# A change to a kernel

A Trainium2 kernel in Tile. Each change is traced through the code before it is run; then its result is given, and at the end why.

## The inputs

From the reference program:

~~~python
kernel_name = 'mk_macaron_d1_jaxref_r4_f99b67'
~~~

The reference program's inputs, by name, type and shape:

~~~text
L0_attn_x: float32 [4, 1024, 512]
L0_attn_Wq: float32 [512, 512]
L0_attn_bq: float32 [512]
L0_attn_Wk: float32 [128, 512]
L0_attn_bk: float32 [128]
L0_attn_Wv: float32 [128, 512]
L0_attn_bv: float32 [128]
L0_attn_Wo: float32 [512, 512]
L0_attn_bo: float32 [512]
L0_ffn_w_gate_up: float32 [4096, 512]
L0_ffn_w_proj: float32 [512, 2048]
~~~

## The kernel

This version passes the check below. Parts that the changes do not touch are left out, as marked.

~~~python
from contextlib import ExitStack
import numpy as np
import concourse.bass as bass
import concourse.tile as tile
from concourse import mybir
from concourse._compat import with_exitstack
from concourse.masks import make_identity
F32 = mybir.dt.float32
BF16 = mybir.dt.bfloat16
F32R = mybir.dt.float32r
AF = mybir.ActivationFunctionType
ALU = mybir.AluOpType
AX = mybir.AxisListType
PSUM = bass.MemoryType.PSUM
DRAM = bass.MemoryType.DRAM
P = 128
D = 512
H = 2048
HQ, HKV, HD = 32, 8, 16
G = HQ // HKV
SLOT = 32
W = 256
GROUP = 64
# ... lines 24 to 26 left out
DC = D // P
HC = H // P
@with_exitstack
def tile_macaron_block(
    ctx: ExitStack,
    tc: tile.TileContext,
    x: bass.AP,
    wq: bass.AP,
    bq: bass.AP,
    wk: bass.AP,
    bk: bass.AP,
    wv: bass.AP,
    bv: bass.AP,
    wo: bass.AP,
    bo: bass.AP,
    w_gate_up: bass.AP,
    w_proj: bass.AP,
# ... lines 44 to 46 left out
):
    nc = tc.nc
    B, T, _ = x.shape
    NT = T // P
    NB = T // 512
    KV = HKV * HD
    const = ctx.enter_context(tc.tile_pool(name="const", bufs=1))
    xpool = ctx.enter_context(tc.tile_pool(name="xpool", bufs=2 * NT))
    small = ctx.enter_context(tc.tile_pool(name="small", bufs=4))
    ident = const.tile([P, P], F32, name="ident")
    make_identity(nc, ident)
    ident16 = const.tile([P, P], BF16, name="ident16")
    nc.vector.tensor_copy(ident16, ident)
    ones = const.tile([P, 1], F32, name="ones")
    nc.gpsimd.memset(ones, 1.0)
    mhalf = const.tile([P, 4], F32, name="mhalf")
    nc.gpsimd.memset(mhalf, -0.5)
    dram = ctx.enter_context(tc.tile_pool(name="dram", bufs=1, space=DRAM))
# ... lines 65 to 150 stand in the diff
        n = len(tiles)
        mv = small.tile([P, n, 2], F32, tag="mv", name=f"mv_{label}")
        for i, t in enumerate(tiles):
            st = small.tile([P, 6], F32, tag="st", name=f"st_{label}_{i}")
            nc.vector.bn_stats(st, t)
            nc.vector.bn_aggr(mv[:, i, :], st)
        var = small.tile([P, n], F32, tag="var", name=f"var_{label}")
        nc.vector.tensor_scalar(var, mv[:, :, 1], LN_EPS, None, ALU.add)
        rstd = small.tile([P, n], F32, tag="rstd", name=f"rstd_{label}")
        inverse_root(rstd, var, n)
        for i, t in enumerate(tiles):
            xn = pool.tile([P, D], F32, tag=tag, name=f"xn_{label}_{i}", bufs=bufs)
            nc.vector.tensor_scalar(
                xn, t, mv[:, i, 0:1], rstd[:, i : i + 1], ALU.subtract, ALU.mult
            )
            yield xn
    def turned(xn, label, ps, tag, dst, low=None):
        pt = ps.tile([P, DC, P], F32, tag=tag, name=f"pxn_{label}")
        for c in range(DC):
            nc.tensor.transpose(pt[:, c, :], xn[:, c * P : (c + 1) * P], ident)
        nc.scalar.copy(dst, pt)
        if low is not None:
# ... lines 173 to 190 stand in the diff
        def normalize(self, k, some, rows, ps, tag):
            if k not in self.inputs:
                pool = self.wp if k % 2 else self.even
                self.inputs[k] = [
                    pool.tile([P, DC, 512], F32R, tag=n, name=f"{n}_{self.label}_{k}", bufs=1)
                    for n in ("xT", "xL")
                ]
            xT, xL = self.inputs[k]
            label = f"{self.label}_{k}_{some[0]}"
            for i, xn in zip(some, normal_rows(self.tiles(k, some), label, rows, "xn")):
# ... lines 201 to 210 stand in the diff
                            pg,
                            lhsT=self.weights[k, hc][:, c, part, :],
                            rhs=xp[:, c, :],
                            start=(c == 0 and n == 0),
# ... lines 215 to 224 stand in the diff
                self.accs[k] = [acc]
            else:
                acc = self.accs[k][0]
                sq = wp.tile([P, 512], F32, tag="sq", name=f"sq_{label}", bufs=1)
                nc.gpsimd.tensor_tensor(sq, h, h, ALU.mult)
                if (k, hc) == self.order[-1]:
# ... lines 231 to 239 stand in the diff
        def project(self, k, hc, parts, some):
            if hc == 0 and 0 in some:
                self.pos[k] = [
                    self.ps.tile([P, D], F32, tag="po", name=f"po_{self.label}_{k}_{i}")
                    for i in range(4)
                ]
            for i in some:
                for n, h in enumerate(parts):
                    nc.tensor.matmul(
                        self.pos[k][i],
                        lhsT=h[:, i * P : (i + 1) * P],
                        rhs=w_pT[hc],
                        start=(hc == 0 and n == 0),
                        stop=(hc == HC - 1 and n == 1),
                    )
        def factors(self, k):
            label = f"{self.label}_{k}"
            pq = self.ps.tile([P, 4], F32, tag="gu", name=f"pq_{label}")
            for i in range(4):
                for n, acc in enumerate(self.accs[k]):
                    nc.tensor.matmul(
                        pq[:, i : i + 1],
                        lhsT=acc[:, i * P : (i + 1) * P],
                        rhs=ones,
                        start=(n == 0),
                        stop=(n == len(self.accs[k]) - 1),
                    )
            ms = small.tile([P, 4], F32, tag="ms", name=f"ms_{label}")
            nc.vector.tensor_scalar(ms, pq, 1.0 / H, RMS_EPS, ALU.mult, ALU.add)
            inv = small.tile([P, 4], F32, tag="inv", name=f"inv_{label}")
            inverse_root(inv, ms, 4)
            half = small.tile([P, 4], F32, tag="half", name=f"half_{label}")
            nc.vector.tensor_scalar(half, inv, 0.5, None, ALU.mult)
            return half
        def end(self, k, half):
            b, tb, which = self.blocks[k]
            for i, t in enumerate(self.tiles(k)):
                nc.vector.scalar_tensor_tensor(
                    t, self.pos[k][i], half[:, i : i + 1], t, ALU.mult, ALU.add
                )
                if which == "z":
                    at = (tb * 4 + i) * P
                    nc.sync.dma_start(out[b, at : at + P, :], t)
                    if b + 2 < B:
                        self.later.append((2 + i, lambda i=i: load_x(b + 2, tb * 4 + i)))
        def run(self):
            with tc.tile_pool(name=f"f{self.label}", bufs=2, reuse_waits="tile") as wp, tc.tile_pool(
# ... lines 287 to 319 stand in the diff
                    self.project(*behind, [0, 1])
                share(n, 4)
                if behind is not None:
                    self.project(*behind, [2, 3])
                    if behind[1] == HC - 1:
                        self.end(behind[0], self.factors(behind[0]))
                rest()
                if short:
                    share(n, 2)
                if k + 1 < len(self.blocks) and 4 <= hc < 12 and hc % 2 == 0:
                    for turn in self.normalize(k + 1, [hc // 2 - 2], self.wp, self.ps, "gu"):
                        self.later.append((hc + 1, turn))
                for step in [step for step in self.later if step[0] == hc]:
                    self.later.remove(step)
                    step[1]()
            for i in range(4):
                for behind in due:
                    self.project(*behind, [i])
                if i == 1:
                    half = self.factors(k)
            self.end(k, half)
            if self.beside is not None:
# ... lines 342 to 347 stand in the diff
            self.issued, self.allowed, self.over, self.at = 0, 0, set(), {}
        def load(self, upto=None):
            if upto is not None:
                self.allowed = max(self.allowed, self.order.index(upto) + 1)
            while self.issued < self.allowed:
                n = self.issued
                if n >= 4 and self.order[n - 4] not in self.over:
                    return
                key = self.order[n]
                name = "_".join(map(str, key))
                tiles = [
                    self.pool.tile([P, T], F32R, tag=t, name=f"{t}_{name}") for t in ("p0", "p1", "p2")
                ]
                self.at[key] = tiles
                self.issued += 1
                LOADERS[key[0]](key, tiles)
        def done(self, key):
            self.over.add(key)
            self.load()
    def load_heads(key, tiles):
        _, b, g = key
        q, k = at[b].d_q, at[b].d_k
        nc.sync.dma_start(
            tiles[0].bitcast(F32), q[g * G * HD : (g + 1) * G * HD].rearrange("m r t -> (m r) t")
        )
        for part in range(2):
            nc.sync.dma_start(
                tiles[1 + part].bitcast(F32),
                k[part, g * HD : (g + 1) * HD]
                .rearrange("d r t -> (d r) t")
                .unsqueeze(0)
                .to_broadcast([G, 2 * HD, T]),
            )
    def load_weights(n):
        def load(key, tiles):
            for i in range(n[0], n[1]):
                nc.sync.dma_start(
                    tiles[i - n[0]].bitcast(F32), d_w[i].rearrange("p c k -> p (c k)")
                )
            if n[0] == 3 and key[1] < B:
                t = tiles[2].bitcast(F32)
                for src, at, m in ((bq, 0, D), (bk, D, KV), (bv, D + KV, KV)):
                    nc.sync.dma_start(t[:, at : at + m], src.partition_broadcast(P))
                for src, at in ((cos, D + 2 * KV), (sin, D + 2 * KV + NT * HD)):
                    nc.sync.dma_start(t[:, at : at + NT * HD], src.rearrange("p i d -> p (i d)"))
        return load
# ... lines 394 to 400 left out
    }
    def attention_input_output(new, old, then):
        n_in = B if new is None else new.b
        with tc.tile_pool(name=f"ai{n_in}", bufs=1, reuse_waits="tile") as wp, tc.tile_pool(
            name=f"aip{n_in}", bufs=1, space=PSUM, reuse_waits="tile"
        ) as ps:
            put = old.project_out(wp, ps, 2 if new is not None else 6) if old is not None else None
            def follow(i):
                if i == 0:
                    for n in range(then.AHEAD):
# ... lines 411 to 416 stand in the diff
                while old.after:
                    old.after.pop(0)()
                for i in range(NT):
                    put(i, range(DC - 1, DC) if i < 6 else range(DC))
                    if 2 <= i < 6:
                        follow(i - 2)
            else:
                steps = new.project_in(wp, ps)
                for n, step in enumerate(steps):
                    step()
                    if put is not None:
                        if 1 <= n < 3:
                            old.after.pop(0)()
                        for i in {3: (0, 1), 4: (2, 3), 8: (4,)}.get(n, ()):
                            put(i, range(DC))
# ... lines 432 to 434 left out
                places.load(("m", n_in, 0))
                if put is not None:
                    for i in range(5, NT):
                        put(i, range(DC))
            for kind in ("out", "t1", "t2"):
                if new is not None or kind == "out":
                    places.done((kind, n_in))
    class Attention:
        STEPS = NB * NT
        ITEMS = NT * 2
        FIRST = 3
        EARLY = (FIRST * ITEMS + 4) * G
        def __init__(self, b):
            self.b = b
            self.d_q = dram.tile([D, 2, T], F32, tag="d_q", name=f"d_q_{b}", bufs=2)
            self.d_k = dram.tile([2, KV, 2, T], F32, tag="d_k", name=f"d_k_{b}", bufs=2)
            self.d_o = dram.tile([HQ, 2, HD, T], F32, tag="d_o", name=f"d_o_{b}", bufs=2)
            self.aT, self.after, self.when = {}, [], 0
            self.counts, self.turns = [0] * G, [0] * HKV
            self.pm, self.mT, self.mrows = {}, {}, {}
            self.early_rows = None
            self.turning = []
        def project_in(self, wp, ps):
# ... lines 458 to 460 left out
            b_qkv = aux[:, : D + 2 * KV]
            cos_sb, sin_sb = (
                aux[:, at : at + NT * HD].rearrange("p (i d) -> p i d", d=HD)
                for at in (D + 2 * KV, D + 2 * KV + NT * HD)
# ... lines 465 to 468 left out
            def normalize(i):
                xTs[i] = wp.tile([P, DC, P], F32, tag="axT", name=f"axT_{b}_{i}", bufs=2)
                rows = self.early_rows if i == 0 else None
                if rows is None:
                    (rows,) = normal_rows([xt[b, i]], f"a_{b}_{i}", wp, "xn")
                turned(rows, f"a_{b}_{i}", ps, "pt", xTs[i])
            def project(i):
# ... lines 476 to 508 left out
            def turn(i):
                qr = rotated.pop(i)
                at = slice(i * P, (i + 1) * P)
                pt = ps.tile([P, DC, P], F32, tag="pqT", name=f"pqT_{b}_{i}")
                pk = ps.tile([P, P], F32, tag="pkT", name=f"pkT_{b}_{i}")
                for c in range(DC):
                    nc.tensor.transpose(pt[:, c, :], qr[:, c * P : (c + 1) * P], ident)
                nc.tensor.transpose(pk, qr[:, D:], ident)
                high = wp.tile([P, DC + 1, P], F32R, tag="high", name=f"qh_{b}_{i}")
                low = wp.tile([P, DC + 1, P], F32R, tag="low", name=f"ql_{b}_{i}")
                for n, src in ((slice(0, DC), pt), (DC, pk)):
                    nc.scalar.copy(high[:, n], src)
                    nc.vector.tensor_tensor(low[:, n], src, high[:, n].bitcast(F32), ALU.subtract)
                for part, t in enumerate((high, low)):
                    nc.sync.dma_start(
                        self.d_q[:, part, at].rearrange("(c p) t -> p c t", p=P),
                        t[:, :DC, :].bitcast(F32),
                    )
                    for r in range(2):
                        nc.sync.dma_start(self.d_k[part, :, r, at], t[:, DC, :].bitcast(F32))
# ... lines 529 to 536 left out
        def divide(self, c, wp):
            b, at = self.b, slice(c * 8, (c + 1) * 8)
            n = 8 * T // P
            narrow = wp.tile([P, n], F32, tag="den", name=f"den_{b}_{c}", bufs=2)
# ... lines 541 to 579 left out
        def maxima(self, j, ps, bufs, passes):
# ... lines 581 to 584 left out
            if g not in self.pm:
                self.pm[g] = ring.tile([P, NT, G, 2], F32, tag="pm", name=f"pm_{self.b}_{g}")
            pm = self.pm[g]
            tag = "sm" if bufs < 4 else "gu"
            s = ps.tile([P, 512], F32, tag=tag, name=f"sm_{self.b}_{g}_{j}_{n}", bufs=bufs)
            at = slice(j * SLOT, (j + 1) * SLOT)
            def step(part):
                if part < 2:
                    nc.tensor.matmul(
                        s,
                        lhsT=q[at, i * P : (i + 1) * P],
                        rhs=k[part][at, half * 512 : (half + 1) * 512],
                        start=(part == 0),
                        stop=(part == 1),
                    )
            def end():
                nc.vector.tensor_reduce(pm[:, i, j, half : half + 1], s, AX.X, ALU.max)
                self.turns[g] += 1
                if self.turns[g] == G * self.ITEMS:
                    self.subtract_maxima(g, ps, bufs)
                    places.done(("m", self.b, g))
            passes.append(step)
            return end
        def subtract_maxima(self, g, ps, bufs):
            b = self.b
            m = small.tile([P, NT, G], F32, tag="m", name=f"m_{b}_{g}")
            nc.vector.tensor_reduce(m, self.pm[g], AX.X, ALU.max, negate=True)
            mst = small.tile([P, G, 2, NT], F32, tag="mst", name=f"mst_{b}_{g}")
            by_head = m.rearrange("p i j -> p j i")
            nc.vector.tensor_copy(mst[:, :, 0, :].bitcast(F32R), by_head)
            nc.vector.tensor_tensor(
                mst[:, :, 1, :].bitcast(F32R), by_head, mst[:, :, 0, :], ALU.subtract
            )
            rows = G * 2 * NT
            tag = "sm" if bufs < 4 else "gu"
            def turn():
                pt = ps.tile([P, 512], F32, tag=tag, name=f"pmT_{b}_{g}", bufs=bufs)
                nc.tensor.transpose(pt[:rows, :P], mst.rearrange("p j r i -> p (j r i)"), ident)
                mrow = small.tile([rows, P], F32R, tag="mrow", name=f"mrow_{b}_{g}", bufs=2)
                nc.vector.tensor_copy(mrow, pt[:rows, :P])
                self.mT[g] = dram.tile([rows, P], F32, tag="d_m", name=f"d_m_{b}_{g}", bufs=HKV)
                nc.sync.dma_start(self.mT[g], mrow.bitcast(F32))
                if g == 0:
                    self.maxima_in(g, ring, 1)
            self.turning.append(turn)
        def maxima_in(self, g, wp, bufs):
            t = wp.tile([P, T], F32R, tag="mT", name=f"mT_{self.b}_{g}", bufs=bufs)
            flat = self.mT[g].rearrange("(j r i) t -> j r (i t)", j=G, r=2)
            for j in range(G):
                nc.sync.dma_start(t[j * SLOT : j * SLOT + 2, :].bitcast(F32), flat[j])
# ... lines 635 to 641 stand in the diff
                (0.8, "s", 1),
            ):
                if share >= at:
                    places.load((kind, self.b, g))
            if n == 4 and self.turning:
                self.turning.pop(0)()
            if share < 0:
                return
            if sum(self.counts) + n <= min(share, 1.0) * self.EARLY:
                passes, ends = [], []
                for e in range(n):
                    ends.append(self.maxima(sum(self.counts) % G, ps, 4, passes))
                together(passes, ends)
        def heads(self, keep):
            b = self.b
            with tc.tile_pool(name=f"ac{b}", bufs=2, reuse_waits="tile") as wp, tc.tile_pool(
                name=f"acp{b}", bufs=1, space=PSUM, reuse_waits="tile"
            ) as ps, tc.manual_schedule():
                self.run(keep, wp, ps)
        def run(self, keep, wp, ps):
            b = self.b
            o = None
            def scores(g, qh, kc, pair, passes):
                name = f"{b}_{g}_{qh}_{kc}_{pair}"
                s = ps.tile([P, 2, 512], F32, tag="s", name=f"s_{name}", bufs=2)
                keys, queries = slice(kc * P, (kc + 1) * P), slice(qh * 512, (qh + 1) * 512)
                q, *k = places.at["s", b, g]
                def step(part):
                    for e in range(2):
                        r = (2 * pair + e) * SLOT
                        at = slice(r, r + (SLOT if part < 2 else 2))
                        nc.tensor.matmul(
                            s[:, e, :],
                            lhsT=k[part][at, keys] if part < 2 else ones_r[at, :],
                            rhs=(q if part < 2 else self.mrows[g])[at, queries],
                            start=(part == 0),
                            stop=(part == 2),
                        )
                w = wp.tile([P, 2, 512], F32, tag="e", name=f"e_{name}", bufs=4)
                def end():
                    nc.scalar.activation(w, s, AF.Exp, scale=1.0 / HD**0.5)
                passes.append(step)
                return w, end
            def weigh(g, qh, kc, es):
# ... lines 686 to 696 left out
                if kc == NT - 1:
# ... lines 698 to 705 left out
                    if qh == NB - 1 and g % 2 == 1:
# ... lines 707 to 710 left out
            places.load(("t2", b + 1) if b + 1 < B else ("out", B))
            for n in range(HKV * self.STEPS):
                g, qh, kc = n // self.STEPS, n // NT % NB, n % NT
                if n % self.STEPS == 4 and g > 0:
                    places.done(("s", b, g - 1))
                if n % self.STEPS > 0 and g + 1 < HKV and g + 1 in self.mT and g + 1 not in self.mrows:
                    self.maxima_in(g + 1, wp, 2)
                if self.after and n in (self.when + 7, self.when + 12):
                    self.after.pop(0)()
                if n == HKV * self.STEPS - 8 and b + 1 < B:
# ... lines 721 to 723 left out
                turn = self.turning.pop(0) if self.turning else None
                first, *sides = pattern[n % 4]
                es = {}
                for pair, heads in zip((first, 1 - first), sides):
                    passes, beside = [], []
                    es[pair], end = scores(g, qh, kc, pair, passes)
                    ends = [end]
                    for j in heads:
                        if n > 0 and self.counts[j] < HKV * self.ITEMS:
                            ends.append(self.maxima(j, ps, 3, beside))
                    together(passes, ends, beside, late=pair != first)
                if late is not None:
                    weigh(*late)
                if turn is not None:
                    turn()
                late = g, qh, kc, es
            weigh(*late)
            places.done(("s", b, HKV - 2))
            places.done(("s", b, HKV - 1))
    def together(passes, ends, beside=(), late=False):
        for part in range(3):
            for step in passes:
                step(part)
            for step in beside:
                if part >= late:
# ... lines 749 to 765 stand in the diff
        places.order += [(kind, b) for kind in ("in", "out", "t1", "t2")]
        places.order += [("m", b, 0), ("m", b, 1), ("m", b, 2), ("s", b, 0)]
        for g in range(Attention.FIRST, HKV):
            places.order += [("m", b, g), ("s", b, g - Attention.FIRST + 1)]
        places.order += [("s", b, g) for g in range(HKV - Attention.FIRST + 1, HKV)]
    places.order.append(("out", B))
    def stage(b):
# ... lines 773 to 779 stand in the diff
    for b in range(B):
        then.run()
        with tc.tile_pool(name=f"out{b}", bufs=1, side="right", reuse_waits="tile") as keep:
            at[b].heads(keep)
            then = stage(b + 1)
            attention_input_output(at[b + 1] if b + 1 < B else None, at[b], then)
    then.run()
def rope_tables(t):
    f = np.float32
    inv = f(1.0) / f(ROPE_BASE) ** (np.arange(0, HD, 2, dtype=f) / f(HD))
    ang = np.arange(t, dtype=f)[:, None] * inv[None, :].astype(f)
    c, s = np.cos(ang), np.sin(ang)
    tables = np.concatenate([c, c], 1), np.concatenate([-s, s], 1)
    return [
        np.ascontiguousarray(a.astype(f).reshape(t // P, P, HD).transpose(1, 0, 2)) for a in tables
# ... lines 795 to 808 left out
def kernel(**inputs):
    import concourse.bacc as bacc
    from concourse.bass_utils import run_bass_kernel_spmd as run
    nc = bacc.Bacc("TRN2", target_bir_lowering=False, num_devices=1)
    arrays = {f"in_{n}_dram": np.ascontiguousarray(inputs[n]) for n in _INS}
# ... lines 814 to 822 left out
    r = run(nc, [arrays], core_ids=[0])
    return r.results[0]["out_0_dram"]
~~~

## The check

Each version is built for the chip and then run in the instruction-level simulator with its race detector on. The run must end, and the outputs must be finite and agree with the reference within bounds. A version can fail by a data race, a semaphore race, a deadlock, NaN or inf, wrong values, a read of memory that it has not written, or a refusal by the build. The simulator fills memory that was never written with NaN and refuses most reads of bytes that still belong to an earlier tile. Tile gives a tile its slot at its first write; tiles of one tag take their slots in the order in which the code first writes them, while other ready work may be reordered; a deadlock over slots is found when the kernel is built.

## Change 1, to the kernel above

~~~diff
--- before.py
+++ after.py
@@ -65,86 +65,20 @@
     d_w = dram.tile([5, P, DC, W], F32, name="d_w")
     ones_r = const.tile([P, P], F32R, name="ones_r")
     nc.vector.tensor_copy(ones_r, ones.to_broadcast([P, P]))
-    d_guT = dram.tile([HC, P, DC * 2 * P], F32, name="d_guT")
+    d_guT = dram.tile([HC, P, DC * 2 * P], BF16, name="d_guT")
     w_pT = [const.tile([P, D], F32R, name=f"w_pT{c}") for c in range(HC)]
-    streamed = ctx.enter_context(tc.tile_pool(name="streamed", bufs=4))
-    vs = const.tile([P, NT, HKV, SLOT], F32, name="vs")
-    nc.gpsimd.memset(vs[:, :, :, HD:], 1.0)
+    streamed = ctx.enter_context(tc.tile_pool(name="streamed", bufs=3))
     xt = {}
     def load_x(b, i):
         t = xpool.tile([P, D], F32, tag="x", name=f"x_{b}_{i}")
         nc.sync.dma_start(t, x[b, i * P : (i + 1) * P, :])
         xt[b, i] = t
-    def gate_up_tile(name):
-        return streamed.tile([P, DC, 2, P], F32R, tag="guT", name=name)
-    def gate_up(label, hc):
-        t = gate_up_tile(f"guT_{label}_{hc}")
-        nc.sync.dma_start(t.rearrange("p c g k -> p (c g k)").bitcast(F32), d_guT[hc])
-        return t
-    def ternary_weights(hc, wp, ps):
-        w = wp.tile([P, 12, P], F32, tag="w", name=f"w_{hc}")
-        r = slice(hc * P, (hc + 1) * P)
-        ru = slice(H + hc * P, H + (hc + 1) * P)
-        nc.sync.dma_start(w[:, 0:4, :], w_gate_up[r, :].rearrange("p (c k) -> p c k", k=P))
-        nc.sync.dma_start(w[:, 4:8, :], w_gate_up[ru, :].rearrange("p (c k) -> p c k", k=P))
-        nc.sync.dma_start(w[:, 8:12, :], w_proj[:, r].rearrange("(c p) k -> p c k", p=P))
-        n = 12 * P
-        ng = n // GROUP
-        def sixteen(name, bufs=1):
-            return wp.tile([P, n], BF16, tag=name, name=f"{name}_{hc}", bufs=bufs)
-        wb = sixteen("wb", 2)
-        nc.scalar.copy(wb, w.rearrange("p c k -> p (c k)"))
-        mean = small.tile([P, ng], F32, tag="wmean", name=f"wmean_{hc}")
-        nc.vector.tensor_reduce(
-            mean, wb.rearrange("p (a k) -> p a k", k=GROUP), AX.X, ALU.add, apply_absolute_value=True
-        )
-        scale = small.tile([P, ng], BF16, tag="wscale", name=f"wscale_{hc}")
-        nc.vector.tensor_scalar(scale, mean, 1.0 / GROUP, 1e-8, ALU.mult, ALU.max)
-        wide = sixteen("wide")
-        nc.scalar.copy(
-            wide.rearrange("p (a k) -> p a k", k=GROUP),
-            scale.unsqueeze(2).to_broadcast([P, ng, GROUP]),
-        )
-        bits = mybir.dt.uint16
-        double = sixteen("double")
-        nc.vector.tensor_scalar(double.bitcast(bits), wb.bitcast(bits), 0x7FFF, None, ALU.bitwise_and)
-        nc.vector.tensor_scalar(double, double, 2.0, None, ALU.mult)
-        mask = double
-        nc.vector.tensor_tensor(mask, double, wide, ALU.is_gt)
-        q = sixteen("wq", 2)
-        nc.vector.tensor_scalar(q.bitcast(bits), wb.bitcast(bits), 0x8000, None, ALU.bitwise_and)
-        nc.vector.tensor_tensor(q.bitcast(bits), q.bitcast(bits), wide.bitcast(bits), ALU.bitwise_or)
-        nc.vector.tensor_tensor(q, q, wb, ALU.subtract)
-        nc.vector.tensor_tensor(q, q, wb, ALU.add)
-        nc.vector.tensor_tensor(q, q, mask, ALU.mult)
-        w_guT = gate_up_tile(f"guT_{hc}")
-        for part in range(3):
-            pt = ps.tile([P, DC, P], BF16, tag="gu", name=f"pw_{hc}_{part}")
-            for c in range(DC):
-                at = (part * DC + c) * P
-                nc.tensor.transpose(pt[:, c, :], q[:, at : at + P], ident16)
-            if part < 2:
-                nc.scalar.copy(w_guT[:, :, part, :], pt)
-            else:
-                nc.scalar.copy(w_pT[hc].rearrange("p (c k) -> p c k", k=P), pt)
-        nc.sync.dma_start(d_guT[hc], w_guT.rearrange("p c g k -> p (c g k)").bitcast(F32))
-        return w_guT
-    def attention_weights(n, wp, ps):
-        src, at, r = [
-            *[(wq, 0, r) for r in range(DC)],
-            (wk, D, 0),
-            (wv, D + KV, 0),
-            *[(wo, D + 2 * KV, r) for r in range(DC)],
-        ][n]
-        w = wp.tile([P, D], F32, tag="wa", name=f"wa_{n}")
-        nc.sync.dma_start(w, src[r * P : (r + 1) * P, :])
-        pt = ps.tile([P, DC, P], F32, tag="gu", name=f"pwa_{n}")
-        for c in range(DC):
-            nc.tensor.transpose(pt[:, c, :], w[:, c * P : (c + 1) * P], ident)
-        wT = wp.tile([P, DC, P], F32, tag="waT", name=f"waT_{n}")
-        nc.scalar.copy(wT, pt)
-        i, at = divmod(at + r * P, W)
-        nc.sync.dma_start(d_w[i, :, :, at : at + P], wT)
+    def narrow_tile(name):
+        return streamed.tile([P, DC, 2, P], BF16, tag="g16", name=name)
+    def widened(t, name):
+        w = streamed.tile([P, DC, 2, P], F32R, tag="guT", name=name)
+        nc.scalar.copy(w, t)
+        return w
     def inverse_root(dst, src, n):
         nc.gpsimd.tensor_tensor(dst, src, mhalf[:, :n], ALU.pow)
     def normal_rows(tiles, label, pool, tag, bufs=1):
@@ -173,18 +107,24 @@
             nc.vector.tensor_tensor(low, pt, dst.bitcast(F32), ALU.subtract)
     class FeedForward:
         AHEAD = 3
-        def __init__(self, blocks, label, prepare=None, beside=None):
-            self.blocks, self.label, self.prepare, self.beside = blocks, label, prepare, beside
-            self.lag = 1 if prepare is not None else 2
+        LAG = 2
+        def __init__(self, blocks, label, beside=None, begin=0):
+            self.blocks, self.label, self.beside, self.begin = blocks, label, beside, begin
             self.order = [(k, hc) for k in range(len(blocks)) for hc in range(HC)]
             self.inputs, self.pos, self.accs, self.weights = {}, {}, {}, {}
             self.later = []
+            self.narrow = {}
             self.first = tc.tile_pool(name=f"x{label}", bufs=1, reuse_waits="tile")
             self.even = self.first.__enter__()
         def fetch(self, n):
-            if n < len(self.order) and (self.prepare is None or self.order[n][0] > 0):
+            if n < len(self.order):
                 k, hc = self.order[n]
-                self.weights[k, hc] = gate_up(f"{self.label}_{k}", hc)
+                t = self.narrow[n] = narrow_tile(f"g16_{self.label}_{k}_{hc}")
+                nc.sync.dma_start(t.rearrange("p c g k -> p (c g k)"), d_guT[hc])
+        def widen(self, n):
+            if n < len(self.order):
+                k, hc = self.order[n]
+                self.weights[k, hc] = widened(self.narrow.pop(n), f"guT_{self.label}_{k}_{hc}")
         def tiles(self, k, some=range(4)):
             b, tb, _ = self.blocks[k]
             return [xt[b, tb * 4 + i] for i in some]
@@ -201,10 +141,12 @@
                 cut = slice(i * P, (i + 1) * P)
                 yield lambda: turned(xn, f"{label}_{i}", ps, tag, xT[:, :, cut], xL[:, :, cut])
         def hidden(self, k, hc):
-            wp, ps, label = self.wp, self.ps, f"{self.label}_{k}_{hc}"
+            gate, up = self.products(k, hc)
+            return self.halves(*self.squares(k, hc, self.gated(k, hc, gate), up))
+        def products(self, k, hc):
             gu = []
             for part in range(2):
-                pg = ps.tile([P, 512], F32, tag="gu", name=f"gu_{label}_{part}")
+                pg = self.ps.tile([P, 512], F32, tag="gu", name=f"gu_{self.label}_{k}_{hc}_{part}")
                 for c in range(DC):
                     for n, xp in enumerate(self.inputs[k]):
                         nc.tensor.matmul(
@@ -215,10 +157,15 @@
                             stop=(c == DC - 1 and n == 1),
                         )
                 gu.append(pg)
-            sg = wp.tile([P, 512], F32, tag="sg", name=f"sg_{label}", bufs=1)
-            nc.scalar.activation(sg, gu[0], AF.Silu)
+            return gu
+        def gated(self, k, hc, gate):
+            sg = self.wp.tile([P, 512], F32, tag="sg", name=f"sg_{self.label}_{k}_{hc}", bufs=1)
+            nc.scalar.activation(sg, gate, AF.Silu)
+            return sg
+        def squares(self, k, hc, sg, up):
+            wp, label = self.wp, f"{self.label}_{k}_{hc}"
             h = wp.tile([P, 512], F32, tag="h", name=f"h_{label}")
-            nc.vector.tensor_tensor(h, sg, gu[1], ALU.mult)
+            nc.vector.tensor_tensor(h, sg, up, ALU.mult)
             if hc == 0:
                 acc = wp.tile([P, 512], F32, tag="acc", name=f"acc_{label}")
                 nc.gpsimd.tensor_tensor(acc, h, h, ALU.mult)
@@ -231,9 +178,11 @@
                     self.accs[k].append(sq)
                 else:
                     nc.gpsimd.tensor_tensor(acc, acc, sq, ALU.add)
-            high = wp.tile([P, 512], F32R, tag="high", name=f"high_{label}", bufs=self.lag + 1)
+            return h, label
+        def halves(self, h, label):
+            high = self.wp.tile([P, 512], F32R, tag="high", name=f"high_{label}", bufs=self.LAG + 1)
             nc.scalar.copy(high, h)
-            low = wp.tile([P, 512], F32R, tag="low", name=f"low_{label}", bufs=self.lag + 1)
+            low = self.wp.tile([P, 512], F32R, tag="low", name=f"low_{label}", bufs=self.LAG + 1)
             return (high, low), lambda: nc.vector.tensor_tensor(
                 low, h, high.bitcast(F32), ALU.subtract
             )
@@ -287,33 +236,21 @@
                 name=f"fp{self.label}", bufs=4, space=PSUM, reuse_waits="tile"
             ) as ps:
                 self.wp, self.ps = wp, ps
-                if 0 not in self.inputs:
-                    for turn in self.normalize(0, [0, 1, 2, 3], wp, ps, "gu"):
-                        turn()
-                if self.prepare is not None:
+                with tc.manual_schedule():
                     self.chunks()
-                else:
-                    with tc.manual_schedule():
-                        self.chunks()
             self.first.__exit__(None, None, None)
         def chunks(self):
             last, short = len(self.order) - 1, len(self.order) <= 2 * HC
             def share(n, banks):
                 if self.beside is not None:
-                    self.beside(self.ps, (n - 1) / (last - 2), banks)
+                    self.beside(self.ps, (n - self.begin) / (last - 1 - self.begin), banks)
             due = []
-            for n in range(self.AHEAD):
-                if self.order[n] not in self.weights:
-                    self.fetch(n)
             for n, (k, hc) in enumerate(self.order):
                 self.fetch(n + self.AHEAD)
-                if self.prepare is not None:
-                    made = self.prepare(k, hc, self.ps)
-                    if made is not None:
-                        self.weights[k, hc] = made
                 parts, rest = self.hidden(k, hc)
+                self.widen(n + 1)
                 due.append((k, hc, parts))
-                behind = due.pop(0) if len(due) > self.lag else None
+                behind = due.pop(0) if len(due) > self.LAG else None
                 if short:
                     share(n, 2)
                 if behind is not None:
@@ -342,6 +279,177 @@
                 self.beside(self.ps, 1.0, 4)
             for _, step in self.later:
                 step()
+    class First(FeedForward):
+        def run(self):
+            with tc.tile_pool(name="wstage", bufs=1) as stage, tc.tile_pool(
+                name="f0a", bufs=2
+            ) as wp, tc.tile_pool(name="fp0a", bufs=4, space=PSUM) as ps, tc.manual_schedule():
+                self.stage, self.wp, self.ps = stage, wp, ps
+                self.w, self.wb, self.wide, self.twice, self.q = {}, {}, {}, {}, {}
+                self.groups()
+            self.first.__exit__(None, None, None)
+        def load(self, hc):
+            if hc >= HC:
+                return
+            w = self.stage.tile([P, 12, P], F32, tag="w", name=f"w_{hc}")
+            r = slice(hc * P, (hc + 1) * P)
+            ru = slice(H + hc * P, H + (hc + 1) * P)
+            nc.sync.dma_start(w[:, 0:4, :], w_gate_up[r, :].rearrange("p (c k) -> p c k", k=P))
+            nc.sync.dma_start(w[:, 4:8, :], w_gate_up[ru, :].rearrange("p (c k) -> p c k", k=P))
+            nc.sync.dma_start(w[:, 8:12, :], w_proj[:, r].rearrange("(c p) k -> p c k", p=P))
+            self.w[hc] = w
+        def sixteen(self, name, hc, bufs=1):
+            return self.stage.tile([P, 12 * P], BF16, tag=name, name=f"{name}_{hc}", bufs=bufs)
+        def cast(self, hc):
+            if hc < HC:
+                self.wb[hc] = self.sixteen("wb", hc, 3)
+                nc.scalar.copy(self.wb[hc], self.w.pop(hc).rearrange("p c k -> p (c k)"))
+        def double(self, hc):
+            if hc < HC:
+                self.twice[hc] = self.sixteen("twice", hc, 2)
+                nc.scalar.activation(self.twice[hc], self.wb[hc], AF.Abs, scale=2.0)
+        def scales(self, hc):
+            if hc >= HC:
+                return lambda: None
+            ng = 12 * P // GROUP
+            by_group = self.wb[hc].rearrange("p (a k) -> p a k", k=GROUP)
+            mean = small.tile([P, ng], F32, tag="wmean", name=f"wmean_{hc}")
+            nc.vector.tensor_reduce(mean, by_group, AX.X, ALU.add, apply_absolute_value=True)
+            scale = small.tile([P, ng], BF16, tag="wscale", name=f"wscale_{hc}")
+            nc.vector.tensor_scalar(scale, mean, 1.0 / GROUP, 1e-8, ALU.mult, ALU.max)
+            def widen():
+                self.wide[hc] = self.sixteen("wide", hc)
+                nc.scalar.copy(
+                    self.wide[hc].rearrange("p (a k) -> p a k", k=GROUP),
+                    scale.unsqueeze(2).to_broadcast([P, ng, GROUP]),
+                )
+            return widen
+        def signs(self, hc):
+            if hc >= HC:
+                return
+            bits, wide, mask = mybir.dt.uint16, self.wide.pop(hc), self.twice[hc]
+            nc.vector.tensor_tensor(mask, mask, wide, ALU.is_gt)
+            q = self.q[hc] = self.sixteen("wq", hc)
+            nc.vector.tensor_scalar(
+                q.bitcast(bits), self.wb[hc].bitcast(bits), 0x8000, None, ALU.bitwise_and
+            )
+            nc.vector.tensor_tensor(q.bitcast(bits), q.bitcast(bits), wide.bitcast(bits), ALU.bitwise_or)
+        def quantize(self, hc):
+            if hc >= HC:
+                return
+            q, wb, mask = self.q[hc], self.wb.pop(hc), self.twice.pop(hc)
+            nc.vector.tensor_tensor(q, q, wb, ALU.subtract)
+            nc.vector.tensor_tensor(q, q, wb, ALU.add)
+            nc.vector.tensor_tensor(q, q, mask, ALU.mult)
+        def transpose(self, hc):
+            q = self.q.pop(hc)
+            w16 = narrow_tile(f"g16_{hc}")
+            for part in range(3):
+                pt = self.ps.tile([P, DC, P], BF16, tag="gu", name=f"pw_{hc}_{part}")
+                for c in range(DC):
+                    at = (part * DC + c) * P
+                    nc.tensor.transpose(pt[:, c, :], q[:, at : at + P], ident16)
+                if part < 2:
+                    nc.scalar.copy(w16[:, :, part, :], pt)
+                else:
+                    nc.scalar.copy(w_pT[hc].rearrange("p (c k) -> p c k", k=P), pt)
+            nc.sync.dma_start(d_guT[hc], w16.rearrange("p c g k -> p (c g k)"))
+            self.weights[0, hc] = self.weights[1, hc] = widened(w16, f"guT_{hc}")
+        def attention_weights(self, n):
+            src, at, r = [
+                *[(wq, 0, r) for r in range(DC)],
+                (wk, D, 0),
+                (wv, D + KV, 0),
+                *[(wo, D + 2 * KV, r) for r in range(DC)],
+            ][n]
+            w = self.sixteen("wb", f"a{n}", 3).bitcast(F32)[:, :D]
+            nc.sync.dma_start(w, src[r * P : (r + 1) * P, :])
+            def turn():
+                pt = self.ps.tile([P, DC, P], F32, tag="gu", name=f"pwa_{n}")
+                for c in range(DC):
+                    nc.tensor.transpose(pt[:, c, :], w[:, c * P : (c + 1) * P], ident)
+                wT = self.sixteen("twice", f"a{n}", 2).bitcast(F32)[:, :D]
+                wT = wT.rearrange("p (c k) -> p c k", k=P)
+                nc.scalar.copy(wT, pt)
+                i, col = divmod(at + r * P, W)
+                nc.sync.dma_start(d_w[i, :, :, col : col + P], wT)
+            return turn
+        def groups(self):
+            for i in range(4):
+                load_x(0, i)
+            self.load(0)
+            for i in range(4, NT):
+                load_x(0, i)
+            for turn in self.normalize(0, [0, 1, 2, 3], self.wp, self.ps, "gu"):
+                turn()
+            self.cast(0)
+            self.load(1)
+            widen = self.scales(0)
+            widen()
+            self.double(0)
+            self.cast(1)
+            self.load(2)
+            widen = self.scales(1)
+            self.signs(0)
+            self.cast(2)
+            self.load(3)
+            self.double(1)
+            widen()
+            self.quantize(0)
+            units, parts, sg, made = {}, {}, {}, {}
+            def finish(k, c):
+                if (k, c) in made:
+                    units[k, c] = self.squares(k, c, sg.pop((k, c)), made.pop((k, c))[1])
+            def start(k, c):
+                made[k, c] = self.products(k, c)
+                sg[k, c] = self.gated(k, c, made[k, c][0])
+            for i in range(HC + 2):
+                finish(0, i - 1)
+                if 2 <= i:
+                    for some in ([0, 1], [2, 3]):
+                        self.project(0, i - 2, parts[0, i - 2][0], some)
+                widen = self.scales(i + 2)
+                if (0, i - 1) in units:
+                    parts[0, i - 1] = self.halves(*units.pop((0, i - 1)))
+                    parts[0, i - 1][1]()
+                if i < HC:
+                    self.transpose(i)
+                self.signs(i + 1)
+                if i < 2:
+                    for turn in self.normalize(1, [2 * i, 2 * i + 1], self.wp, self.ps, "gu"):
+                        turn()
+                if i >= 2:
+                    start(1, i - 2)
+                self.cast(i + 3)
+                self.load(i + 4)
+                self.double(i + 2)
+                widen()
+                if i >= 2:
+                    finish(1, i - 2)
+                if i < HC:
+                    start(0, i)
+                self.quantize(i + 1)
+                if 2 <= i < 2 + NT:
+                    load_x(1, i - 2)
+            self.end(0, self.factors(0))
+            turns = {}
+            for n in range(2):
+                turns[n] = self.attention_weights(n)
+            for c in range(2):
+                parts[1, c] = self.halves(*units.pop((1, c)))
+                parts[1, c][1]()
+            for c in range(HC):
+                if c + 2 < HC:
+                    parts[1, c + 2] = self.halves(*units.pop((1, c + 2)))
+                self.project(1, c, parts[1, c][0], [0, 1])
+                if c in turns:
+                    turns[c]()
+                self.project(1, c, parts[1, c][0], [2, 3])
+                if c + 2 < HC:
+                    parts[1, c + 2][1]()
+                if c + 2 < 10:
+                    turns[c + 2] = self.attention_weights(c + 2)
+            self.end(1, self.factors(1))
     class Places:
         def __init__(self, pool):
             self.pool, self.order = pool, []
@@ -411,6 +519,8 @@
                         then.fetch(n)
                 for turn in then.normalize(0, [i], wp, ps, "pt"):
                     turn()
+                if i == 3:
+                    then.widen(0)
             if new is None:
                 for i in range(6):
                     put(i, range(DC - 1))
@@ -635,7 +745,7 @@
             self.mrows[g] = t
         def early(self, ps, share, n):
             for at, kind, g in (
-                (0.0, "m", 1),
+                (0.05, "m", 1),
                 (0.3, "m", 2),
                 (0.5, "s", 0),
                 (0.6, "m", self.FIRST),
@@ -749,17 +859,10 @@
                     step(part - late)
         for end in ends:
             end()
-    for b in range(2):
-        for i in range(NT):
-            load_x(b, i)
-    with tc.tile_pool(name="wstage", bufs=2) as stage:
-        def prepare(k, hc, ps):
-            if k == 0:
-                return ternary_weights(hc, stage, ps)
-            if 2 <= hc < 12:
-                attention_weights(hc - 2, stage, ps)
-        FeedForward([(0, tb, "a") for tb in range(NB)], "0a", prepare=prepare).run()
+    First([(0, tb, "a") for tb in range(NB)], "0a").run()
     ring = ctx.enter_context(tc.tile_pool(name="ring", bufs=4, side="right"))
+    vs = ring.tile([P, NT, HKV, SLOT], F32, tag="vs", name="vs", bufs=1)
+    nc.gpsimd.memset(vs[:, :, :, HD:], 1.0)
     places = Places(ring)
     at = [Attention(b) for b in range(B)]
     for b in range(B):
@@ -773,7 +876,7 @@
         blocks = [(b - 1, tb, "z") for tb in range(NB)] if b > 0 else []
         if b + 1 < B:
             blocks += [(b + 1, tb, "a") for tb in range(NB)]
-        return FeedForward(blocks, f"{b}", beside=at[b].early if b < B else None)
+        return FeedForward(blocks, f"{b}", beside=at[b].early if b < B else None, begin=4 if b == 0 else 1)
     places.load(("t2", 0))
     then = stage(0)
     attention_input_output(at[0], None, then)
~~~

### Trace

1. Hunks in order.
- `d_guT` becomes BF16. `streamed` goes from 4 to 3 slots per tag. `vs` leaves `const`. `ternary_weights` and `attention_weights` go. `narrow_tile` (tag `g16`) and `widened` (tag `guT`) arrive.
- `FeedForward` loses `prepare`, gets `LAG = 2`, `begin`, `narrow`; `fetch` loads BF16 and `widen` makes the F32R tile.
- `hidden` is cut into `products`, `gated`, `squares`, `halves`; tags `gu`, `sg`, `h`, `acc`, `sq`, `high`, `low` keep their names.
- `run`/`chunks` lose the first normalization and the first fetches; `share` is rescaled.
- New class `First`: pools `wstage` (bufs 1), `f0a` (bufs 2), `fp0a` (PSUM, bufs 4), two blocks interleaved in `groups`.
- `follow` calls `then.widen(0)` at `i == 3`; `early` moves 0.0 to 0.05; the top level runs `First`, and `vs` comes from `ring`; `stage` passes `begin`.

2. Sizes. `vs` has shape `[P, NT, HKV, SLOT]`. `normalize(1, [2 * i, 2 * i + 1], ...)` for i = 0, 1 covers block 1, tiles 4 to 7, so NB = 2 and NT = 8 fit the printed code. HC = 16, DC = 4.

3. `streamed` with 3 slots: does `guT` run short in `First`? `transpose(i)` writes guT_i; `start(1, i - 2)` in the same trip still reads guT_(i-2). Live at once: i, i-1, i-2, which is three. At i = 3, guT_3 needs the slot of guT_0, whose last reader `start(1, 0)` stands in trip 2. `if i < HC: self.transpose(i)` stops new ones at 16. It fits exactly. `g16` is read by `widened` and by the store inside the same call, so it turns over freely.

4. Later stages: `then.fetch(n)` for n = 0, 1, 2 fills the three `g16` slots; `then.widen(0)` follows at `i == 3`. `chunks` then does `self.fetch(3)`, whose slot was freed by that widen, and `hidden` reads `weights[k, 0]`, written by it. `self.widen(n + 1)` serves trip n + 1. At n = 1, `fetch(4)` takes the slot freed by `widen(1)` of trip 0. Names and order close.

5. Stage tiles in `First`. `w` (1 slot): `self.cast(i + 3)` pops w before `self.load(i + 4)`. `wb` (3): at trip i, wb_(i+1) lives to `quantize(i + 1)`, wb_(i+2) is live, wb_(i+3) is written: three. `twice` (2): i+1 and i+2. `wide` (1): `signs(i + 1)` is done with it before `widen()`. `wq` (1): `transpose(i)` reads wq_i before `signs(i + 1)` writes the next. The start-up lines leave w_3, wb_1, wb_2, twice_1, wide_1, and q_0 quantized, which is what trip 0 takes. These all turn over.

6. PSUM: `fp0a` has 4 slots for `gu` and 4 for `po`, 8 banks of 2 KiB. Does `made` hold too many? `start(0, i)` leaves its up bank until `finish(0, i)` at the head of trip i+1; `start(1, i - 2)` is finished before `start(0, i)`. At most four banks wait on code already written. `po` for block 1 is first written after `self.end(0, ...)`, which reads the block 0 banks. No bank is stuck.

7. `acc`, `sq`: two `acc` tiles live for the whole loop in a pool of bufs 2. `sq` has one slot; only (1, 15) is kept, by the append at `self.order[-1]`, and `finish(1, 15)` at i = 17 is the last `squares`. `factors(1)` reads it at the end. This holds.

8. `h`: how long do its tiles live? `h = wp.tile([P, 512], F32, tag="h", name=f"h_{label}")` gives no `bufs`, and `wp` is `self.wp`, here `tc.tile_pool(name="f0a", bufs=2)`. So two slots. `finish` puts the tile in `units[k, c]`. For block 0, `self.halves(*units.pop((0, i - 1)))` reads it in the same trip. For block 1 the only pops are `units.pop((1, c))` in the loops after `self.end(0, self.factors(0))`, that is after all 18 trips.

9. The trips by hand, with slots A and B.
- i = 1: `finish(0, 0)` writes h_0_0 in A; halves reads it; A is free once `low` is made.
- i = 2: `finish(0, 1)` writes h_0_1 (B); its halves run; `finish(1, 0)` writes h_1_0 in A, kept.
- i = 3: `finish(0, 2)` writes h_0_2 in B; halves run, B is free; `finish(1, 1)` writes h_1_1 in B, kept.
- i = 4: `finish(0, 3)` wants a slot for h_0_3. A holds h_1_0, B holds h_1_1. Both still have readers in `halves`, in code after the loop.

10. Can another order free them? The readers of h_1_0 in `halves` are `nc.scalar.copy(high, h)` and the `low` subtraction. They stand after the loop, under `tc.manual_schedule()`. Should that copy be moved up, `high` has `bufs=self.LAG + 1` = 3 slots, and tiles of one tag are first written in code order, so high_1_0 comes after high_0_15. high_0_15 needs h_0_15, which needs a slot after h_0_3 in the `h` order. That is a cycle on any schedule. `First` is printed whole from `run` to `groups`, and overrides neither `squares` nor `halves`, so nothing enlarges `h`.

11. Is it a stale read instead? A slot is released only after all accessors of its tile, the late ones included, so the allocation waits rather than overwriting; Tile tracks this at the build.

12. Space before that: `w_pT` 32 KiB, `xpool` 32, `streamed` 3 × (2 + 4) = 18, the even inputs 16, `wstage` 6 + 9 + 6 + 3 + 3 = 27, `f0a` 16 + 2 + 4 + 4 + 2 + 6 + 6 + 2 = 42. That is 167 KiB plus small constants, well below the roughly 208 KiB that the Trainium skill's SBUF page calls usable. No refusal for space in `First`.

13. Operand legality: `nc.scalar.activation(..., AF.Abs, scale=2.0)` is SBUF to SBUF on ScalarE; the `d_guT` DMAs move BF16 to BF16, so no cast on the sync queue; the bitcast `wb` slot gives 768 fp32, of which `[:, :D]` takes 512. `vs` is assigned before `attention_input_output` runs. Nothing here comes ahead of step 9.

14. Weighing: the single finding is certain on every schedule and is met when slots are assigned. Sixteen `h` tiles of block 1 must outlive the loop in a tag of two slots, and h_0_3 can never be placed. The forecast is a deadlock over slots reported while the kernel is built.

Verdict before the run: it deadlocks (chance of passing: 3 in 100).

### Result

The version deadlocked.

~~~text
DeadlockException: Deadlock detected!
Tile h_0a_0_3_641 (needed by I-642, InstTensorTensor from kernel.py::168) is waiting for a slot of tag 'h' of pool 'f0a' (bufs=2); all of that tag's slots are held by h_0a_1_0_505, h_0a_1_1_611.
Tile gu_0a_1_2_0_688 (needed by I-689, InstMatmult from kernel.py::152) is waiting for a slot of tag 'gu' of pool 'fp0a' (bufs=4); all of that tag's slots are held by gu_0a_0_3_1_625, pw_4_0_663, pw_4_1_669, pw_4_2_675.
If the tiles on a line above must be live at the same time, raise bufs= for their tag or give some of them another tag.
  line 924, in kernel: with tile.TileContext(nc) as tc:
~~~

## Trying a fix

Steps 8 to 10 found this fault: `h_0a_0_3` waits in tag `h` of `f0a`, whose 2 slots `h_0a_1_0` and `h_0a_1_1` keep past the loop. The `gu` line, with `pw_4_0` to `pw_4_2` and `gu_0a_0_3_1` held, follows from that stalled multiply. `First` needs `HC` slots.

~~~diff
--- before.py
+++ after.py
@@ -109,4 +109,5 @@
         AHEAD = 3
         LAG = 2
+        HELD = 2
         def __init__(self, blocks, label, beside=None, begin=0):
             self.blocks, self.label, self.beside, self.begin = blocks, label, beside, begin
@@ -165,5 +166,5 @@
         def squares(self, k, hc, sg, up):
             wp, label = self.wp, f"{self.label}_{k}_{hc}"
-            h = wp.tile([P, 512], F32, tag="h", name=f"h_{label}")
+            h = wp.tile([P, 512], F32, tag="h", name=f"h_{label}", bufs=self.HELD)
             nc.vector.tensor_tensor(h, sg, up, ALU.mult)
             if hc == 0:
@@ -281,4 +282,5 @@
                 step()
     class First(FeedForward):
+        HELD = HC
         def run(self):
             with tc.tile_pool(name="wstage", bufs=1) as stage, tc.tile_pool(
~~~

At i = 16, h_1_0 to h_1_14 and h_0_15 fill 16 slots; h_0_15 has been read before h_1_15 is written at i = 17, so `HC` suffices. `First` grows by 28 KiB from 167 to 195 KiB, plus constants and `small`, still below about 208. Later stages keep two slots. The main risk is their space, near the limit because `ring` now holds `vs`, or a fault hidden behind this one. Chance of passing: 86 in 100.

The patched version passed the check.

The run confirms that sixteen slots of tag `h` in `First` remove the deadlock; the patched version was not run on a chip. The try's reason for the risk in later stages was wrong: `vs` already took the same 8 KiB in `const`, so holding it in `ring` adds nothing there, and the patch leaves those stages' two slots as they were. The patch cures the fault and keeps the change's interleaving. It gives up 28 KiB per partition and leaves no spare slot: `finish(1, 15)` needs the slot of h_0_15, so its write waits for that tile's readers. `HELD = HC + 1` in `First` would remove that wait for 2 KiB more.

## Why change 1 failed

Tiles of one tag that are live at the same time need as many slots. The rule comes from the code and the message. In the earlier kernel `hidden` wrote `h` and `high` for one chunk, and `rest()` wrote `low` in the same trip, so no `h` tile was kept across trips and two slots sufficed.

On a chip. The build stops while the instructions are being ordered, so no program exists and nothing reaches a chip.

The trace in hindsight. The forecast before the first run was right. Steps 8 to 10 decided it: the pops after the loop, the slots by trip, and the ordering through `high`. They rest on printed lines alone.

Step 6 ends "No bank is stuck". In the stopped build all four `gu` slots are held, as a consequence of the missing `h` slot; its count of the waiting banks stands.

The 167 KiB of step 12 left room for the cure: the patched version, with 28 KiB more in `First`, built and passed. No second fault showed.

To carry over. When a loop is split so that one block's results are kept and consumed only after the loop, count the tiles of each tag live at once, the other block's included, against `bufs`, and check whether in-order first writes of the consumer's tag forbid an earlier release.
